# A change to a kernel

A Trainium2 kernel in Tile for eight cores. Each change is traced through the code before it is run; then its result is given, and at the end why.

## The inputs

From the reference program:

~~~python
kernel_name = 'mk_perceiver_d1_seqx_r4_e1e522'
~~~

The reference program's inputs, by name, type and shape, before any split over the cores:

~~~text
x: bfloat16 [64, 64, 256]
ctx_768: bfloat16 [64, 256, 192]
L0_xattn_Wv: bfloat16 [128, 256]
L0_xattn_bv: bfloat16 [128]
L0_xattn_Wt: bfloat16 [128, 192]
L0_xattn_bt: bfloat16 [128]
L0_attn_wq: bfloat16 [256, 256]
L0_attn_bq: bfloat16 [256]
L0_attn_wk: bfloat16 [256, 256]
L0_attn_bk: bfloat16 [256]
L0_attn_wv: bfloat16 [256, 256]
L0_attn_bv: bfloat16 [256]
L0_attn_wo: bfloat16 [256, 256]
L0_attn_bo: bfloat16 [256]
L0_ffn_router_w: bfloat16 [256, 14]
L0_ffn_w1: bfloat16 [14, 256, 512]
L0_ffn_b1: bfloat16 [14, 512]
L0_ffn_w2: bfloat16 [14, 512, 256]
L0_ffn_b2: bfloat16 [14, 256]
~~~

## The kernel

This version passes the check below. Parts that the changes do not touch are left out, as marked.

~~~python
from concourse import bass, mybir
from concourse.libnrt import PhysicalAddress, get_dma_mask_from_physical, logical_to_physical_core_id
BF = mybir.dt.bfloat16
F32 = mybir.dt.float32
I16 = mybir.dt.int16
U32 = mybir.dt.uint32
I32 = mybir.dt.int32
A = mybir.AluOpType
ACTF = mybir.ActivationFunctionType
X = mybir.AxisListType.X
ENG = mybir.EngineType
E = 14
NT = 4
PHASES = (((0, 1, 2, 3), 64, 7),)
PHASE_OF = {t: i for i, (tiles, _, _) in enumerate(PHASES) for t in tiles}
LN_EPS = 1e-5
ARMS = 128
def input_shard_spec():
    ax = ("core_a", "core_b", "hbm")
    return {"x": (ax, None, None), "ctx_768": (ax, None, None)}
HOPS = {"VV": 0.13, "AA": 0.15, "GG": 0.1, "PP": 0.0, "VA": 0.13, "VP": 0.17, "VG": 0.15, "PV": 0.2, "PA": 0.2, "PG": 0.2, "AV": 0.13, "AP": 0.2, "AG": 0.19}
SWITCH = 0.11
LEAD = 0.5
LOAD = 1.3
WINDOW = 0.04
BANKS = 7
FILL = 0.131
TICK = 3.413
BUSY = 1.75
class Bank:
    def __init__(self, shape, dt, name, long=False):
        self.shape, self.dt, self.name, self.long = shape, dt, name, long
        self.ap, self.users = None, 0
    def __getitem__(self, k):
        return self.ap[k]
    def rearrange(self, *a, **k):
        return self.ap.rearrange(*a, **k)
class Op:
    def __init__(self, num, engs, fn, banks, prio, rows, table, lat, cfg):
        self.num, self.engs, self.fn, self.banks, self.prio, self.rows, self.table, self.lat, self.cfg = num, engs, fn, banks, prio, rows, table, lat, cfg
        self.main = min(engs, key=engs.get)
        self.cost = min(engs.values())
        self.preds, self.succs, self.first = set(), [], 0.0
class Sched:
    def __init__(self, avail):
        self.avail = avail
        self.ops, self.writer, self.readers = [], {}, {}
        self.clock0, self.ticks0, self.prio, self.group = {}, {}, 0.0, (0, 0)
    def __call__(self, engs, cost, fn, r=(), w=(), prio=0.0, rows=1.0, table=None, lat=0.0, cfg="f"):
        banks = [b for b in dict.fromkeys((*r, *w)) if isinstance(b, Bank)]
        op = Op(len(self.ops), engs if isinstance(engs, dict) else {engs: cost}, fn, banks, prio + self.prio, rows, table, lat, cfg)
        op.group = self.group
        op.label = str(getattr(w[0], "name", w[0]))
        for b in banks:
            b.users += 1
        for k in r:
            op.first = max(op.first, self.avail.get(k, 0.0))
            if k in self.writer:
                op.preds.add(self.writer[k])
        for k in w:
            op.preds.update(self.readers.pop(k, ()))
            if k in self.writer:
                op.preds.add(self.writer[k])
        for k in r:
            self.readers.setdefault(k, []).append(op)
# ... lines 66 to 69 left out
        for p in op.preds:
            p.succs.append(op)
        self.ops.append(op)
    def plan(self, nudge):
        n = len(self.ops)
        level, end, start, eng_of = [0.0] * n, [None] * n, [0.0] * n, [None] * n
        for o in reversed(self.ops):
            m = 0.0
            for s in o.succs:
                m = max(m, level[s.num] - s.prio - nudge[s.num] + HOPS.get(o.main + s.main, 0.2))
            level[o.num] = o.prio + nudge[o.num] + o.cost + o.lat + m
        free = [(0.0, i) for i in range(BANKS)]
        clock = dict.fromkeys("PAVGXZ", 0.0)
        clock.update(self.clock0)
        ticks, table, cfg, held = dict(self.ticks0), "exp", "f", 0
        users, num = {}, {}
        left = [len(o.preds) for o in self.ops]
        ready, steps = {}, []
        def enter(o):
            est = {}
            for e in o.engs:
                est[e] = max([o.first] + [end[p.num] + HOPS.get(eng_of[p.num] + e, 0.2) for p in o.preds])
            ready[o] = est
        def pe(t, cost, rows):
            tick = int(t / TICK)
            slow = 1.0 if ticks.get(tick - 1, 0.0) >= BUSY else 1.6
            ticks[tick] = ticks.get(tick, 0.0) + rows * cost
            return cost * slow
        for o in self.ops:
            if not left[o.num]:
                enter(o)
        while ready:
            cands, first = {}, {}
            nfree = len(free)
            for o, est in ready.items():
                new = 0
# ... lines 106 to 110 left out
                if new > nfree:
                    continue
                bank_t = free[new - 1][0] + 0.2 if new else 0.0
                best = None
                for e, cost in o.engs.items():
# ... lines 116 to 174 left out
    def tail(self, end):
        store = 0.0
        for f in sorted(end[o.num] for o in self.last):
            store = max(store, f + 2.2) + 1.3
        return store + 2.0
    def emit(self, plan, make_bank, filler, load):
        steps, _, _, num = plan
        for o, e, fill, table in steps:
            if fill:
                filler(fill)
            if table:
                load(table)
            for b in o.banks:
                if b.ap is None:
                    b.ap = make_bank(b, num[b])
            if len(o.engs) > 1:
                o.fn(e)
            else:
                o.fn()
def kernel(tc, ins, outs):
    nc = tc.nc
    V, ACT, PE, GP, SP = nc.vector, nc.scalar, nc.tensor, nc.gpsimd, nc.sync
    out = outs[0][:]
    ins = {k: v[:] for k, v in ins.items()}
# ... lines 199 to 201 left out
    ):
        def sb(shape, dt, name):
            return cst.tile(shape, dt, name=name)
        rot = {}
        def wk(shape, dt, name, t, n=2):
            k = (name, t % n)
            if k not in rot:
                rot[k] = sb(shape, dt, f"{name}_{t % n}")
            return rot[k]
        avail = {"hv": 4.6, "x": 2.9, "xwt": 3.6, "xwv": 4.7, "rows": 6.0, "ident": 1.8}
        for t in range(NT):
            avail[f"ctx{t}"] = 3.6 + 0.65 * t
        for i, nm in enumerate(("wq", "wk", "wv", "wo")):
            avail[nm + "_n"] = 6.6 + 0.4 * i
        junk = sb([128, 256], BF, "junk")
        jp = ps.tile([128, 512], F32, name="jp", tag=f"bank{BANKS}")
        def filler(n):
            for _ in range(n):
                PE.matmul(jp[:, 0:256], junk[:, 0:128], junk[:], start=True, stop=True)
        eng = {"V": V, "A": ACT, "G": GP}
        def cp(e, dst, src):
            if e == "A":
                ACT.copy(dst, src)
            else:
                eng[e].tensor_copy(dst, src)
        def square(e, dst, src):
            if e == "A":
                ACT.activation(dst, src, ACTF.Square)
            else:
                eng[e].tensor_tensor(dst, src, src, A.mult)
        def cpb(e, dst, src, bias):
            if e == "A":
                ACT.activation(dst, src, ACTF.Identity, bias=bias, scale=1.0)
            else:
                eng[e].tensor_scalar(dst, src, bias, None, A.add)
        def load(table):
            ACT.preload_act_table_set({"exp": "natural_log_exp_and_others", "gelu": "gelu_and_others"}[table])
        do = Sched(avail)
# ... lines 240 to 253 left out
        wn_all = sb([128, 4 * 512], BF, "wn_all")
        wn = {}
        for i, nm in enumerate(("wq", "wk", "wv", "wo")):
            wn[nm] = wn_all[:, 512 * i:512 * i + 512].rearrange("p (c d) -> p c d", c=2)
            SP.dma_start(out=wn[nm], in_=ins["L0_attn_" + nm].rearrange("(c p) d -> p c d", p=128))
        rw = sb([128, 2, E], BF, "rw")
        b1n = sb([128, 512], BF, "b1n")
# ... lines 261 to 273 left out
            SP.dma_start(out=w2[:, e], in_=ins["L0_ffn_w2"][e].rearrange("e (k p) f -> p e k f", p=128))
        every = [sb([128, 8, 256], BF, f"every{t}") for t in range(NT)]
        ident = sb([128, 128], BF, "ident")
        iof = sb([128, 128], F32, "iof")
        pcol = sb([128, 1], F32, "pcol")
        rows = sb([4, 128], BF, "rows")
        epsc = sb([128, 1], F32, "epsc")
        vepsc = sb([128, 1], F32, "vepsc")
        tinyc = sb([128, 1], F32, "tinyc")
        ones = sb([128, 128], BF, "ones")
        wtT = sb([128, 4, 128], BF, "wtT")
        hv = sb([128, 8], F32, "hv")
        hm0 = sb([128, 8], F32, "hm0")
        hm = sb([128, 8], F32, "hm")
        bqh = sb([128, 2, 16], BF, "bqh")
        col1 = sb([128, 2], F32, "col1")
        bvrow = sb([128, 256], BF, "bvrow")
        borow = sb([128, 256], BF, "borow")
        wT = {nm: sb([128, 2, 16, 32] if nm in ("wq", "wk") else [128, 2, 256], BF, nm + "T") for nm in wn}
        nmp = [sb([128, 4, 4, 32], BF, f"nmp{t}") for t in range(NT)]
        vz = [[sb([128, 16, 17], BF, f"vz{t}{b}") for b in range(2)] for t in range(NT)]
        upper = sb([128, 128], BF, "upper")
        identf = sb([128, 128], F32, "identf")
        io14 = sb([128, E], F32, "io14")
        ek = sb([128, E], BF, "ek")
        skf = [sb([128, E * n], I16, f"skf{i}") for i, (_, n, _) in enumerate(PHASES)]
        skp = [sb([128, -(-E // (128 // n))], F32, f"skp{i}") for i, (_, n, _) in enumerate(PHASES)]
        ohs = sb([128, E, 64], BF, "ohs")
        x3 = sb([128, NT, 256], F32, "x3")
        wgt = sb([128, NT], F32, "wgt")
        key = sb([128, NT], F32, "key")
        ohp = [sb([128, 128], BF, f"oh{t}") for t in range(NT)]
        oh = [o_[:, 0:E] for o_ in ohp]
        xn3 = [sb([128, 256], BF, f"xn3_{t}") for t in range(NT)]
        perm_all = sb([128, 3, 896], BF, "perm_all")
        perm = [perm_all[:, t] for t in range(3)] + [sb([128, E * PHASES[PHASE_OF[3]][1]], BF, "perm3")[:]]
        keyr = sb([128, NT, 128], I16, "keyr")
# ... lines 311 to 313 left out
        wvT = sb([128, 2, 128], BF, "wvT")
# ... lines 315 to 327 left out
        ):
          with tc.manual_schedule():
            ACT.preload_act_table_set("natural_log_exp_and_others")
            GP.iota(iof[:], [[1, 128]], base=0, channel_multiplier=0, allow_small_or_imprecise_dtypes=True)
            GP.iota(pcol[:], [[1, 1]], base=0, channel_multiplier=1, allow_small_or_imprecise_dtypes=True)
            GP.dma_start(out=rows[0:1, :], in_=ins["L0_xattn_bv"].unsqueeze(0))
            GP.dma_start(out=rows[1:2, :], in_=ins["L0_xattn_bt"].unsqueeze(0))
            GP.dma_start(out=rows[2:4, :], in_=ins["L0_attn_bq"].rearrange("(c p) -> c p", c=2))
            V.memset(junk[:], 0.5)
            V.memset(epsc[:], LN_EPS)
# ... lines 338 to 340 left out
            V.tensor_scalar(ident[:], iof[:], pcol[:], None, A.is_equal)
            for nm in ("wq", "wk"):
                V.memset(wT[nm][:, :, :, 16:32], 0.0)
            GP.iota(hv[:], [[-16, 8]], base=0, channel_multiplier=1, allow_small_or_imprecise_dtypes=True)
            GP.memset(bvrow[:], 0.0)
            GP.memset(borow[:], 0.0)
            GP.dma_start(out=bvrow[0:1, :], in_=ins["L0_attn_bv"].unsqueeze(0))
            GP.dma_start(out=borow[0:1, :], in_=ins["L0_attn_bo"].unsqueeze(0))
            filler(14)
            do.ticks0[0] = 2.0
            do.clock0.update(V=2.3, G=4.9, A=2.9, P=3.4)
            def c_hm():
                V.tensor_scalar(hm0[:], hv[:], 0.0, None, A.is_ge)
                V.scalar_tensor_tensor(hm[:], hv[:], 15.5, hm0[:], A.is_lt, A.mult)
                V.memset(bqh[:], 0.0)
                for i in range(2):
                    V.tensor_reduce(col1[:, i:i + 1], ident.rearrange("p (i d) -> p i d", d=32)[:, :, 16 + i], X, A.add)
            do("V", 0.5, c_hm, r=["ident", "hv"], w=["hm", "bqh", "col1"])
            for t in range(NT):
                do({"G": 0.46, "V": 0.28}, 0, lambda e, t=t: eng[e].memset(nmp[t][:], 0.0), w=[("nmp", t)])
                def c_vz(e, t=t):
                    for b in range(2):
                        eng[e].memset(vz[t][b][:], 0.0)
                        eng[e].memset(vz[t][b][64 * b:64 * b + 64, :, 16:17], 1.0)
                do({"G": 1.05, "V": 0.85}, 0, c_vz, w=[("vz", t)])
            def c_iotas():
                GP.iota(io14[:], [[1, E]], base=0, channel_multiplier=0, allow_small_or_imprecise_dtypes=True)
                GP.memset(ek[:], 0.0)
                GP.iota(ek[0:1, :], [[1024, E]], base=0, channel_multiplier=0, allow_small_or_imprecise_dtypes=True)
                for ph, (_, n, _) in enumerate(PHASES):
                    per = 128 // n
                    for i in range(per):
                        GP.iota(skp[ph][n * i:n * i + n, :], [[1024 * per, -(-E // per)]], base=1024 * i, channel_multiplier=1, allow_small_or_imprecise_dtypes=True)
            do("G", 0.45, c_iotas, w=["io14", "ek", "skp"])
            for t in range(NT):
                do({"G": 0.25, "V": 0.1}, 0, lambda e, t=t: eng[e].memset(ohp[t][:], 0.0), w=[("oh", t)])
            do({"G": 0.58, "V": 0.2}, 0, lambda e: eng[e].tensor_scalar(upper[:], iof[:], pcol[:], None, A.is_gt), w=["upper"])
            do({"G": 0.58, "V": 0.2}, 0, lambda e: eng[e].tensor_scalar(identf[:], iof[:], pcol[:], None, A.is_equal), w=["identf"])
            for i, (_, n, _) in enumerate(PHASES):
                do("G", 0.014 * n, lambda i=i, n=n: GP.iota(skf[i][:], [[1024, E], [1, n]], base=0, channel_multiplier=0, allow_small_or_imprecise_dtypes=True), w=[("skf", i)])
            do("G", 0.87, lambda: GP.tensor_copy(ohs[:], ident[:, 0:E].unsqueeze(2).to_broadcast([128, E, 64])), r=["ident"], w=["ohs"])
            def layernorm(src, dst, nm, t, rk, wkey):
                st = wk([128, 6], F32, "st" + nm, t, 4)
                mv = wk([128, 2], F32, "mv" + nm, t, 4)
                lv = wk([128, 1], F32, "lv" + nm, t, 4)
                rs = wk([128, 1], F32, "rs" + nm, t, 4)
                k = ("ln" + nm, t)
                do("V", 0.33, lambda: V.bn_stats(st[:], src), r=[rk], w=[(k, "st")])
                do("V", 0.08, lambda: V.bn_aggr(mv[:], st[:]), r=[(k, "st")], w=[(k, "mv")])
                do("A", 0.14, lambda: ACT.activation(lv[:], mv[:, 1:2], ACTF.Ln, bias=epsc[:], scale=1.0), r=[(k, "mv")], w=[(k, "lv")], table="exp")
                do("A", 0.14, lambda: ACT.activation(rs[:], lv[:], ACTF.Exp, scale=-0.5), r=[(k, "lv")], w=[(k, "rs")], table="exp")
                nb = wk([128, 1], F32, "nb" + nm, t, 4)
                def apply(e):
                    if e == "A":
                        ACT.activation(nb[:], mv[:, 0:1], ACTF.Copy, scale=-1.0)
                        ACT.activation(nb[:], nb[:], ACTF.Identity, scale=rs[:])
                        ACT.activation(dst, src, ACTF.Identity, bias=nb[:], scale=rs[:])
                    else:
                        eng[e].tensor_scalar(dst, src, mv[:, 0:1], rs[:], A.subtract, A.mult)
                do({"V": 0.26 if nm == "1" else 0.32, "A": 1.06, "G": 0.5}, 0, apply, r=[rk, (k, "mv"), (k, "rs")], w=[wkey])
            pw = Bank([128, 4, 128], BF, "pw")
            def f():
                for i in range(4):
                    PE.transpose(pw[:, i, :], wt_n[:, 128 * i:128 * i + 128], ident[:])
            do("P", 0.33, f, r=["xwt", "ident"], w=[pw])
            do({"V": 0.33, "A": 0.48}, 0, lambda e: cp(e, wtT[:], pw[:]), r=[pw], w=["wtT"])
            pv_ = Bank([128, 3, 128], BF, "pwv")
            def f():
                PE.transpose(pv_[:, 0, :], wv_n[:, 0:128], ident[:])
                PE.transpose(pv_[:, 1, :], wv_n[:, 128:256], ident[:])
            do("P", 0.13, f, r=["xwv", "ident"], w=[pv_])
            do("A", 0.27, lambda: ACT.copy(wvT[:], pv_[:, 0:2, :]), r=[pv_], w=["wvT"])
            pr_ = Bank([128, 4], BF, "prow")
            do("P", 0.03, lambda: PE.transpose(pr_[:], rows[:], ident[0:4, 0:4]), r=["rows", "ident"], w=[pr_], cfg="4")
            do("A", 0.06, lambda: ACT.copy(colb[:], pr_[:]), r=[pr_], w=["colb"])
            def load_w(nm):
                q = Bank([128, 2, 256], BF, "pw_" + nm)
                def f():
                    for k in range(2):
                        for c in range(2):
                            PE.transpose(q[:, k, c * 128:(c + 1) * 128], wn[nm][:, c, k * 128:(k + 1) * 128], ident[:])
                do("P", 0.24, f, r=[nm + "_n", "ident"], w=[q])
                if nm in ("wq", "wk"):
                    for k in range(2):
                        do("A", 0.27, lambda k=k: ACT.copy(wT[nm][:, k, :, 0:16], q[:, k].rearrange("p (h d) -> p h d", d=16)), r=[q], w=[(nm, k)])
                    if nm == "wk":
                        def f():
                            for c in range(2):
                                V.tensor_scalar(bqh[:, c, 8 * c:8 * c + 8], hm[:], colb[:, 2 + c:3 + c], None, A.mult)
                        do("V", 0.25, f, r=["hm", "colb"], w=["bqh"])
                        pb = Bank([128, 2, 16], F32, "pbq")
                        def f():
                            for k in range(2):
                                for c in range(2):
                                    PE.matmul(pb[:, k, :], wn["wk"][:, c, k * 128:(k + 1) * 128], bqh[:, c, :], start=c == 0, stop=c == 1)
                        do("P", 0.12, f, r=["bqh", "wk_n"], w=[pb])
                        do("V", 0.12, lambda: V.tensor_copy(wT["wk"][:, :, :, 17], pb[:]), r=[pb], w=[("wk", 0), ("wk", 1)])
                else:
                    do("A", 0.48, lambda: ACT.copy(wT[nm][:], q[:]), r=[q], w=[(nm, 0), (nm, 1)])
            def vproj(t):
                xn = wk([128, 256], BF, "xn1", t, 4)
                layernorm(xb[:, t, :], xn[:], "1", t, "x", ("xn1", t))
                p = Bank([128, 2, 128], BF, "pxn")
                def f():
                    for k in range(2):
                        PE.transpose(p[:, k, :], xn[:, k * 128:(k + 1) * 128], ident[:])
                do("P", 0.12, f, r=[("xn1", t), "ident"], w=[p])
                xnT = wk([128, 2, 128], BF, "xnT", t, 4)
                do({"V": 0.2, "A": 0.27}, 0, lambda e: cp(e, xnT[:], p[:]), r=[p], w=[("xnT", t)])
                vps = Bank([128, 128], F32, "vps")
                def f():
                    for k in range(2):
                        PE.matmul(vps[:], wvT[:, k, :], xnT[:, k, :], start=k == 0, stop=k == 1)
# ... lines 454 to 456 left out
                do("V", 0.14, lambda: V.tensor_tensor(vsq[:], vT[t][:], vT[t][:], A.mult), r=[("vT", t)], w=[("vsq", t)])
                vp = Bank([128, 1], F32, "vn2p")
                do("P", 0.03, lambda: PE.matmul(vp[:], vsq[:], ones[:, 0:1], start=True, stop=True), r=[("vsq", t)], w=[vp])
                do("V", 0.07, lambda: V.tensor_copy(vn2[t][:], vp[:]), r=[vp], w=[("vn2", t)])
            def xattn(t):
                ctxf = ctxn[t]
                p = Bank([128, 2, 3, 128], BF, "pctx")
                def f():
                    for b in range(2):
                        for i in range(3):
                            lo = 2 * b * 192 + i * 128
                            PE.transpose(p[:, b, i, :], ctxf[:, lo:lo + 128], ident[:])
                do("P", 0.33, f, r=[f"ctx{t}", "ident"], w=[p])
                cT = wk([128, 2, 3, 128], BF, "cT", t)
                do({"V": 0.47, "A": 0.69}, 0, lambda e: cp(e, cT[:], p[:]), r=[p], w=[("cT", t % 2)])
                tp = Bank([128, 2, 2, 128], F32, "tp")
                def f():
                    PE.matmul(tp[:, :, 0, :], wtT[:, 0, :], cT[:, :, 0, :], start=True, stop=False)
                    PE.matmul(tp[:, :, 0, :], wtT[:, 1, :], cT[:, :, 1, :], start=False, stop=True)
                    PE.matmul(tp[:, :, 1, :], wtT[:, 2, :], cT[:, :, 1, :], start=True, stop=False)
                    PE.matmul(tp[:, :, 1, :], wtT[:, 3, :], cT[:, :, 2, :], start=False, stop=True)
# ... lines 478 to 481 left out
                for b in range(2):
# ... lines 483 to 487 left out
                    def f(cs=cs, o=o, b=b):
                        PE.matmul(dp[o, 0, :], vT[t][:, 64 * b:64 * b + 64], tT[:, cs], start=True, stop=True)
                        PE.matmul(dp[o, 1, :], ones[:, 0:64], tsq[:, cs], start=True, stop=True)
                    do("P", 0.2, f, r=[("tsq", t % 2, b), ("tT", t % 2, b), ("vT", t)], w=[dp], lat=0.06, cfg="h")
                lg = wk([128, 256], F32, "lg", t)
                rd = cs_ = lg
                do("A", 0.45, lambda: ACT.activation(lg[:], dp[:, 1, :], ACTF.Ln, bias=tinyc[:], scale=vn2[t][:]), r=[dp, ("vn2", t)], w=[("lg", t % 2)], table="exp")
                do("A", 0.31, lambda: ACT.activation(rd[:], lg[:], ACTF.Exp, scale=-0.5), w=[("lg", t % 2)], table="exp")
                do("V", 0.34, lambda: V.scalar_tensor_tensor(cs_[:], rd[:], 1e8, dp[:, 0, :], A.min, A.mult), r=[dp], w=[("lg", t % 2)])
                do({"G": 0.64, "V": 0.34}, 0, lambda e: eng[e].tensor_tensor(x2[t][:], cs_[:], xb[:, t, :], A.add), r=[("lg", t % 2), "x"], w=[("x2", t)])
            def attn(t):
                t2 = t % 2
# ... lines 500 to 502 left out
                def f():
                    for k in range(2):
                        PE.transpose(px[:, k, :], xn[:, k * 128:(k + 1) * 128], ident[:])
                do("P", 0.13, f, r=[("xn2", t2)], w=[px])
                xT = wk([128, 2, 128], BF, "xn2T", t, 4)
                do({"V": 0.2, "A": 0.27}, 0, lambda e: cp(e, xT[:], px[:]), r=[px], w=[("xn2T", t)])
                pr, qk = {}, {}
                for nm in ("q", "k"):
                    p = pr[nm] = Bank([128, 4, 128], F32, "pj" + nm, long=nm == "q")
                    def f(p=p, nm=nm):
                        w = wT["w" + nm].rearrange("p k h d -> p k (h d)")
                        for c in range(4):
                            for k in range(2):
                                PE.matmul(p[:, c, :], w[:, k, c * 128:(c + 1) * 128], xT[:, k, :], start=c + k == 0, stop=(c == 3 and k == 1))
                    do("P", 0.53, f, r=[("xn2T", t), ("w" + nm, 0), ("w" + nm, 1)], w=[p])
                    qk[nm] = wk([128, 4, 128], BF, nm + "1", t, 4)
                    do({"A": 0.57, "V": 0.66}, 0, lambda e, p=p, nm=nm: cpb(e, qk[nm][:], p[:], col1[:, 1:2] if nm == "q" else col1[:, 0:1]), r=[p, "col1"], w=[(nm + "1", t)])
                q1, kT, n_ = qk["q"], qk["k"], nmp[t]
                pv = Bank([128, 16, 16], F32, "pv")
                def f():
                    PE.matmul(pv[:], ones[:], bvrow[:], start=True, stop=False)
                    for k in range(2):
                        PE.matmul(pv[:], xT[:, k, :], wT["wv"][:, k, :], start=False, stop=k == 1)
                do("P", 0.42, f, r=[("xn2T", t), ("wv", 0)], w=[pv])
                v = wk([128, 16, 16], F32, "v", t, 4)
                do({"A": 0.27, "V": 0.34}, 0, lambda e: cp(e, v[:], pv[:]), r=[pv], w=[("v", t)])
                for i in range(4):
                    r = slice(32 * i, 32 * i + 32)
                    sp = Bank([128, 4, 64], F32, "sp")
                    def f(r=r, sp=sp):
                        for c in range(4):
                            for b in range(2):
                                o = slice(64 * b, 64 * b + 64)
                                PE.matmul(sp[o, c, :], q1[r, c, o], kT[r, c, o], start=True, stop=True)
                    do("P", 0.09, f, r=[("q1", t), ("k1", t)], w=[sp], rows=0.2, lat=0.16, cfg="s")
                    do("V", 0.34, lambda i=i, sp=sp: V.tensor_reduce(n_[:, :, i, 16], sp[:], X, A.max, negate=True), r=[sp], w=[("nmp", t)])
                def f():
                    for c in range(4):
                        PE.matmul(pr["q"][:, c, :], n_[:, c].rearrange("p i d -> p (i d)"), ident[:], start=False, stop=True, skip_group_check=True)
                do("P", 0.28, f, r=[("nmp", t)], w=[pr["q"]])
                q2 = wk([128, 4, 128], BF, "q2", t)
                do({"A": 0.57, "V": 0.66}, 0, lambda e: cpb(e, q2[:], pr["q"][:], col1[:, 1:2]), r=[pr["q"]], w=[("q2", t2)])
                vz0, vz1 = vz[t]
                for b in range(2):
                    o = slice(64 * b, 64 * b + 64)
                    do({"G": 0.36, "V": 0.2, "A": 0.3}, 0, lambda e, o=o, b=b: cp(e, vz[t][b][o, :, 0:16], v[o]), r=[("v", t)], w=[("vz", t)])
                vv = wk([128, 16, 16], F32, "vv", t)
                do({"G": 0.69, "V": 0.34, "A": 0.3}, 0, lambda e: square(e, vv[:], v[:]), r=[("v", t)], w=[("vv", t2)])
                vn = wk([128, 16], F32, "vn", t)
                rvn = wk([128, 16], F32, "rvn", t)
                do("V", 0.35, lambda: V.tensor_reduce(vn[:], vv[:], X, A.add), r=[("vv", t2)], w=[("vn", t2)])
                def f(e):
                    if e == "A":
                        ACT.activation(rvn[:], vn[:], ACTF.Identity, bias=vepsc[:], scale=1.0)
                    else:
                        eng[e].tensor_scalar(rvn[:], vn[:], 1e-8, None, A.add)
                do({"V": 0.07, "A": 0.1, "G": 0.2}, 0, f, r=[("vn", t2)], w=[("vne", t2)])
                do("V", 0.09, lambda: V.reciprocal(rvn[:], rvn[:]), r=[("vne", t2)], w=[("rvn", t2)])
                op = Bank([128, 16, 17], F32, "op", long=True)
                PT = wk([128, 4, 4, 64], BF, "PT", t, 4)
                for i in range(4):
                    r = slice(32 * i, 32 * i + 32)
                    st = Bank([128, 4, 64], F32, "st")
                    def f(r=r, st=st):
                        for c in range(4):
                            for b in range(2):
                                o = slice(64 * b, 64 * b + 64)
                                PE.matmul(st[o, c, :], kT[r, c, o], q2[r, c, o], start=True, stop=True)
                    do("P", 0.09, f, r=[("k1", t), ("q2", t2)], w=[st], rows=0.2, lat=0.16, cfg="s")
                    do("A", 0.27, lambda i=i, st=st: ACT.activation(PT[:, i], st[:], ACTF.Exp, scale=0.25), r=[st], w=[("PT", t, i)], table="exp")
                    def f(i=i):
                        for c in range(4):
                            h = 4 * c + i
                            for b in range(2):
                                PE.matmul(op[64 * b:64 * b + 64, h, :], PT[:, i, c, :], (vz0, vz1)[b][:, h, :], start=True, stop=True)
                    do("P", 0.17, f, r=[("PT", t, i), ("vz", t)], w=[op, ("av", t)], rows=0.2, cfg="h")
                ov = wk([128, 16, 16], F32, "ov", t)
                al = wk([128, 16], F32, "al", t)
                rs = wk([128, 16], F32, "rs", t)
                w_ = wk([128, 16, 16], F32, "w_", t)
                u_ = ov
                o_ = wk([128, 16, 16], BF, "o_", t)
                do("V", 0.34, lambda: V.tensor_tensor(ov[:], op[:, :, 0:16], v[:], A.mult), r=[op, ("v", t)], w=[("ov", t2)])
                do("V", 0.34, lambda: V.tensor_reduce(al[:], ov[:], X, A.add), r=[("ov", t2)], w=[("al0", t2)])
                do("V", 0.08, lambda: V.tensor_tensor(al[:], al[:], rvn[:], A.mult), r=[("al0", t2), ("rvn", t2)], w=[("al", t2)])
                do({"G": 0.58, "V": 0.34}, 0, lambda e: eng[e].tensor_tensor(w_[:], v[:], al.unsqueeze(2).to_broadcast([128, 16, 16]), A.mult), r=[("al", t2), ("v", t)], w=[("w_", t2)])
                do("V", 0.17, lambda: V.reciprocal(rs[:], op[:, :, 16]), r=[op], w=[("rs", t2)])
                do("V", 0.34, lambda: V.tensor_tensor(u_[:], op[:, :, 0:16], w_[:], A.subtract), r=[op, ("w_", t2)], w=[("u_", t2), ("ov", t2)])
                do({"V": 0.34, "G": 0.58}, 0, lambda e: eng[e].tensor_tensor(o_[:], u_[:], rs.unsqueeze(2).to_broadcast([128, 16, 16]), A.mult), r=[("u_", t2), ("ov", t2), ("rs", t2)], w=[("o_", t2)])
                of = o_.rearrange("p a b -> p (a b)")
                po = Bank([128, 2, 128], BF, "poT")
                def f():
                    for k in range(2):
                        PE.transpose(po[:, k, :], of[:, k * 128:(k + 1) * 128], ident[:])
                do("P", 0.13, f, r=[("o_", t2)], w=[po])
                oT = wk([128, 2, 128], BF, "oT", t)
                do({"A": 0.27, "V": 0.2}, 0, lambda e: cp(e, oT[:], po[:]), r=[po], w=[("oT", t2)])
                pw_ = Bank([128, 256], F32, "pwo")
                def f():
                    PE.matmul(pw_[:], ones[:], borow[:], start=True, stop=False)
                    for k in range(2):
                        PE.matmul(pw_[:], oT[:, k, :], wT["wo"][:, k, :], start=False, stop=k == 1)
                do("P", 0.42, f, r=[("oT", t2), ("wo", 0)], w=[pw_])
                do("V", 0.34, lambda: V.tensor_tensor(x3[:, t, :], pw_[:], x2[t][:], A.add), r=[pw_, ("x2", t)], w=[("x3", t)])
                layernorm(x3[:, t, :], xn3[t][:], "3", t, ("x3", t), ("xn3", t))
            def route(t):
                t2 = t % 2
                px = Bank([128, 2, 128], BF, "pxn3")
                def f():
                    for k in range(2):
                        PE.transpose(px[:, k, :], xn3[t][:, k * 128:(k + 1) * 128], ident[:])
                do("P", 0.13, f, r=[("xn3", t)], w=[px])
                xT = wk([128, 2, 128], BF, "x3T", t)
                do({"A": 0.27, "V": 0.2}, 0, lambda e: cp(e, xT[:], px[:]), r=[px], w=[("x3T", t2)])
                pl = Bank([128, E], F32, "plg")
                def f():
                    for k in range(2):
                        PE.matmul(pl[:], xT[:, k, :], rw[:, k, :], start=k == 0, stop=k == 1)
# ... lines 621 to 624 left out
                ngm = wk([128, 1], F32, "ngm", t)
                do({"V": 0.07, "A": 0.1}, 0, lambda e: cp(e, lgs[:], pl[:]), r=[pl], w=[("lgs", t2)])
                do("V", 0.09, lambda: V.max(mx[:], lgs[:]), r=[("lgs", t2)], w=[("mx", t2)])
                do("V", 0.09, lambda: V.max_index(ix[:], mx[:], lgs[:]), r=[("lgs", t2), ("mx", t2)], w=[("ix", t2)])
                do("V", 0.14, lambda: V.tensor_scalar(oh[t], io14[:], ix[:, 0:1], None, A.is_equal), r=[("ix", t2), "io14"], w=[("oh", t)])
                do({"V": 0.07, "G": 0.2}, 0, lambda e: eng[e].tensor_scalar(ngm[:], mx[:, 0:1], -1.0, None, A.mult), r=[("mx", t2)], w=[("ngm", t2)])
                pc = Bank([128, E], F32, "pcum")
                ph = PHASE_OF[t]
                before = [u for u in PHASES[ph][0] if u < t]
                def f():
                    PE.matmul(pc[:], ones[:], ek[:], start=True, stop=False)
                    for u in before:
                        PE.matmul(pc[:], ones[:], oh[u], start=False, stop=False)
                    PE.matmul(pc[:], upper[:], oh[t], start=False, stop=True)
                do("P", 0.12, f, r=[("oh", u) for u in before + [t]] + ["ek", "upper"], w=[pc])
                kk = wk([128, E], F32, "kk", t)
                do("V", 0.09, lambda: V.scalar_tensor_tensor(kk[:], pc[:], 0.0, oh[t], A.add, A.mult, accum_out=key[:, t:t + 1]), r=[pc, ("oh", t)], w=[("key", t)])
                do("V", 0.37, lambda: V.tensor_scalar(perm[t], skf[ph][:], key[:, t:t + 1], None, A.is_equal), r=[("key", t), ("skf", ph)], w=[("perm", t)])
                ex = wk([128, E], F32, "ex", t)
                sm = wk([128, 1], F32, "sm", t)
                do("A", 0.29, lambda: ACT.activation(ex[:], lgs[:], ACTF.Exp, bias=ngm[:], scale=1.0, accum_out=sm[:]), r=[("lgs", t2), ("ngm", t2)], w=[("sm", t2)], table="exp")
                do("V", 0.08, lambda: V.reciprocal(wgt[:, t:t + 1], sm[:]), r=[("sm", t2)], w=[("wgt", t)])
                kb = wk([128, 128], F32, "kb", t)
                do({"G": 0.35, "V": 0.2}, 0, lambda e: eng[e].tensor_scalar(kb[:], iof[:], 0.0, key[:, t:t + 1], A.mult, A.add), r=[("key", t)], w=[("kb", t2)])
                pk = Bank([128, 128], F32, "pkey")
                do("P", 0.13, lambda: PE.transpose(pk[:], kb[:], identf[:]), r=[("kb", t2), "identf"], w=[pk])
                do({"A": 0.16, "V": 0.2}, 0, lambda e: cp(e, keyr[:, t, :], pk[:]), r=[pk], w=[("keyr", t)])
            for t in range(NT):
                do.group = ("vproj", t)
                vproj(t)
            for t in range(NT):
# ... lines 656 to 658 left out
                if t == 0:
                    do.group = ("load", 0)
                    for nm in wn:
                        load_w(nm)
            for t in range(NT):
# ... lines 664 to 672 left out
            def moe(ph):
# ... lines 674 to 683 left out
                def f():
                    for i, t in enumerate(tiles):
                        PE.transpose(pt[:, 128 * i:128 * i + 128], ohp[t][:], ident[:])
                do("P", 0.06 * len(tiles), f, r=[("oh", t) for t in tiles], w=[pt])
# ... lines 688 to 690 left out
                def f():
                    for t in tiles:
                        PE.matmul(pn[0:1, :], ones[:, 0:1], oh[t], start=t == tiles[0], stop=t == tiles[-1])
                do("P", 0.1, f, r=[("oh", t) for t in tiles], w=[pn], prio=10.0, cfg="c")
                do("V", 0.1, lambda: V.tensor_reduce(cnt[:], pn[0:1, :], X, A.max), r=[pn], w=["cnt"], prio=10.0)
# ... lines 696 to 701 left out
                            do("P", 0.24, lambda p=p, t=t, k=k, gs=gs: PE.matmul(p[:], xn3[t][:, k * 128:(k + 1) * 128], perm[t][:, gs], start=t == tiles[0], stop=t == tiles[-1]),
                               r=[("xn3", t), ("perm", t), ("av", tiles[-1])], w=[p])
                        do({"V": 0.53, "A": 0.43}, 0, lambda e, p=p, k=k, gs=gs: cp(e, xsT[ph][:, k, gs], p[:]), r=[p], w=[("xsT", ph, k, g)] + own_ctx)
                        own_ctx = []
                for g in range(nb):
                    for f_ in range(4):
                        p = Bank([128, per_bank, n], F32, "ph")
                        do("P", 0.23, lambda p=p, f_=f_, g=g: PE.matmul(p[:], b1n[:, f_ * 128:(f_ + 1) * 128], ohs[:, per_bank * g:per_bank * g + per_bank, 0:n], start=True, stop=False),
                           r=["b1n", "ohs", ("av", tiles[-1])] + [("perm", tiles[-1])] * (f_ + 4 * g > 3), w=[p])
                        def f(p=p, f_=f_, g=g):
                            for i in range(per_bank):
                                e = per_bank * g + i
                                for k in range(2):
                                    PE.matmul(p[:, i, :], w1[:, e, k, f_ * 128:(f_ + 1) * 128], xsT[ph][:, k, e * n:(e + 1) * n], start=False, stop=(i == per_bank - 1 and k == 1))
                        do("P", 0.033 * 2 * per_bank, f, r=[("xsT", ph, 0, g), ("xsT", ph, 1, g)], w=[p])
                        do("A", 0.43, lambda p=p, f_=f_, g=g: ACT.activation(hid[ph][:, f_, g * cols:(g + 1) * cols], p.rearrange("p a b -> p (a b)"), ACTF.Gelu), r=[p], w=[("hid", ph, f_, g)], table="gelu")
                for s in range(ns):
                    do("V", 0.06 + 0.05 * len(tiles), lambda s=s: V.tensor_scalar(permT[ph][:, s, :], keyf[:, toks], skp[ph][:, s:s + 1], None, A.is_equal),
                       r=[("keyr", t) for t in tiles] + ["skp"], w=[("permT", ph, s)] + own_wn)
                    own_wn = []
                rows = [min(128, n * (E - per * s)) for s in range(ns)]
                for s in range(ns):
                    p = Bank([128, 256], F32, "py")
                    experts = range(per * s, min(E, per * s + per))
                    def f(p=p, experts=experts):
                        for f_ in range(4):
                            for i, e in enumerate(experts):
                                PE.matmul(p[n * i:n * i + n, :], hid[ph][:, f_, e * n:(e + 1) * n], w2[:, e, f_, :], start=f_ == 0, stop=f_ == 3)
                    do("P", 0.52, f, r=[("hid", ph, f_, g) for f_ in range(4) for g in sorted({e // per_bank for e in experts})], w=[p], cfg="h")
                    do({"A": 0.27, "V": 0.34}, 0, lambda e, p=p, s=s: cp(e, y[ph][0:rows[s], s, :], p[0:rows[s], :]), r=[p, ("permT", ph, 0)], w=[("y", ph, s)])
                do("X", 0.3, lambda: overflow(ph), r=["gate"] + [("keyr", t) for t in tiles] + [("wgt", t) for t in tiles] + [("xsT", ph, k, g) for k in range(2) for g in range(nb)],
                   w=[("x3", t) for t in tiles] + ctx_keys, prio=10.0)
                for t in tiles:
# ... lines 735 to 738 left out
                    for ss in (range(0, 3), range(3, min(6, ns)), range(6, ns)):
                        if not ss:
                            continue
                        def f(p=p, pts=pts, ss=ss):
                            for s in ss:
                                PE.matmul(p[:], permT[ph][0:rows[s], s, pts], y[ph][0:rows[s], s, :], start=False, stop=s == ns - 1)
                        do("P", 0.131 * len(ss), f, r=[("permT", ph, s) for s in ss] + [("y", ph, s) for s in ss], w=[p], prio=0.3 * (NT - t))
                    do("V", 0.4, lambda p=p, t=t: V.scalar_tensor_tensor(fin[t][:], p[:], wgt[:, t:t + 1], x3[:, t, :], A.mult, A.add), r=[p, ("wgt", t), ("x3", t)], w=[("fin", t)])
            def overflow(ph):
                tiles, n, per_bank = PHASES[ph]
# ... lines 749 to 755 left out
                with tc.If(most > n):
                    V.tensor_copy(keyb[:], key[:])
                    V.tensor_copy(skpb[:], skp[ph][:, 0:1])
                    with tc.For_i(n, most, n):
                        V.tensor_scalar(keyb[:], keyb[:], -float(n), None, A.add)
                        V.tensor_scalar(skpb[:], skpb[:], float(n), None, A.add)
                        with tc.For_i(0, E, 1) as e:
                            for t in tiles:
# ... lines 764 to 771 left out
                                PE.matmul(h, b1n[:, f_ * 128:(f_ + 1) * 128], ohs[:, bass.ds(e, 1), :].rearrange("p a s -> p (a s)"), start=True, stop=False)
                                for k in range(2):
                                    PE.matmul(h, w1[:, bass.ds(e, 1), k, f_ * 128:(f_ + 1) * 128].rearrange("p a f -> p (a f)"), fx[:, k], start=False, stop=k == 1)
                            ACT.activation(fh, jp[:, 128:128 + 4 * n].rearrange("p (f s) -> p f s", f=4), ACTF.Gelu)
                            for f_ in range(4):
                                PE.matmul(jp[0:n, 0:256], fh[:, f_], w2[:, bass.ds(e, 1), f_, :].rearrange("p a d -> p (a d)"), start=f_ == 0, stop=f_ == 3)
                            V.tensor_copy(fy[0:n], jp[0:n, 0:256])
                            for t in tiles:
                                h = jp[:, 256 * (t % 2):256 * (t % 2) + 256]
                                PE.matmul(h, fT[0:n, t], fy[0:n], start=True, stop=True)
                                V.scalar_tensor_tensor(x3[:, t, :], h, wgt[:, t:t + 1], x3[:, t, :], A.mult, A.add)
                            V.tensor_scalar(keyb[:], keyb[:], -1024.0, None, A.add)
                            V.tensor_scalar(skpb[:], skpb[:], 1024.0, None, A.add)
                        V.tensor_scalar(keyb[:], keyb[:], 1024.0 * E, None, A.add)
                        V.tensor_scalar(skpb[:], skpb[:], -1024.0 * E, None, A.add)
            for ph in range(len(PHASES)):
                moe(ph)
            do.last = [do.writer[("fin", t)] for t in range(NT)]
            nudge = [0.0] * len(do.ops)
            plan = do.plan(nudge)
            print('TAIL', do.tail(plan[2]), [round(plan[2][o.num], 2) for o in do.last], len(do.ops), file=__import__('sys').stderr)
            do.emit(plan, lambda b, i: ps.tile(b.shape, b.dt, name=b.name, tag=f"bank{i}"), filler, load)
          dst = out.rearrange("b s d -> (b s) d").rearrange("(r t p) d -> p r t d", r=8, t=NT)
          for arm in tc.SwitchCoreId([ENG.Pool, ENG.SP], n=ARMS):
                base = arm.logical - arm.logical % 8
                rank = arm.logical - base
                def phys(r):
                    return logical_to_physical_core_id(base + r, arm.node_id_4, trn_type="TRN2")
                if rank == 0:
                    cc.wait_entry_barrier(synchronizes=[e_[:] for e_ in every])
                    inc = sum(get_dma_mask_from_physical(phys(r), phys(0)).bit_count() for r in range(1, 8))
                    for t in range(NT):
                        cc.wait_inc(cc.sems[t], inc, acquire=[every[t][:]])
                    for t in range(NT):
                        SP.dma_start(out=dst[:, 0, t], in_=fin[t][:])
                        SP.dma_start(out=dst[:, 1:8, t], in_=every[t][:, 1:8])
                else:
                    to = PhysicalAddress.from_phys(phys(0), node_id=arm.node_id_4)
                    for t in range(NT):
# ... lines 811 to 813 left out
~~~

## The check

Each version is built for the chip and then run in the instruction-level simulator with its race detector on. The run must end, and the outputs must be finite and agree with the reference within bounds. A version can fail by a data race, a semaphore race, a deadlock, NaN or inf, wrong values, a read of memory that it has not written, or a refusal by the build. The simulator fills memory that was never written with NaN and refuses most reads of bytes that still belong to an earlier tile. Tile gives a tile its slot at its first write; tiles of one tag take their slots in the order in which the code first writes them, while other ready work may be reordered; a deadlock over slots is found when the kernel is built.

## Change 1, to the kernel above

~~~diff
--- before.py
+++ after.py
@@ -289,7 +289,7 @@
         col1 = sb([128, 2], F32, "col1")
         bvrow = sb([128, 256], BF, "bvrow")
         borow = sb([128, 256], BF, "borow")
-        wT = {nm: sb([128, 2, 16, 32] if nm in ("wq", "wk") else [128, 2, 256], BF, nm + "T") for nm in wn}
+        wT = {nm: sb([128, 2, 16, 32] if nm in ("wq", "wk") else [128, 2, 256], BF, nm + "_T") for nm in wn}
         nmp = [sb([128, 4, 4, 32], BF, f"nmp{t}") for t in range(NT)]
         vz = [[sb([128, 16, 17], BF, f"vz{t}{b}") for b in range(2)] for t in range(NT)]
         upper = sb([128, 128], BF, "upper")
@@ -357,12 +357,12 @@
                     V.tensor_reduce(col1[:, i:i + 1], ident.rearrange("p (i d) -> p i d", d=32)[:, :, 16 + i], X, A.add)
             do("V", 0.5, c_hm, r=["ident", "hv"], w=["hm", "bqh", "col1"])
             for t in range(NT):
-                do({"G": 0.46, "V": 0.28}, 0, lambda e, t=t: eng[e].memset(nmp[t][:], 0.0), w=[("nmp", t)])
+                do({"G": 0.46, "V": 0.28}, 0, lambda e, t=t: eng[e].memset(nmp[t][:], 0.0), w=[("nmp", t, i) for i in range(4)])
                 def c_vz(e, t=t):
                     for b in range(2):
                         eng[e].memset(vz[t][b][:], 0.0)
                         eng[e].memset(vz[t][b][64 * b:64 * b + 64, :, 16:17], 1.0)
-                do({"G": 1.05, "V": 0.85}, 0, c_vz, w=[("vz", t)])
+                do({"G": 1.05, "V": 0.85}, 0, c_vz, w=[("vz", t, 0), ("vz", t, 1)])
             def c_iotas():
                 GP.iota(io14[:], [[1, E]], base=0, channel_multiplier=0, allow_small_or_imprecise_dtypes=True)
                 GP.memset(ek[:], 0.0)
@@ -397,7 +397,7 @@
                         ACT.activation(dst, src, ACTF.Identity, bias=nb[:], scale=rs[:])
                     else:
                         eng[e].tensor_scalar(dst, src, mv[:, 0:1], rs[:], A.subtract, A.mult)
-                do({"V": 0.26 if nm == "1" else 0.32, "A": 1.06, "G": 0.5}, 0, apply, r=[rk, (k, "mv"), (k, "rs")], w=[wkey])
+                do({"V": 0.26 if nm == "1" else 0.32, "A": 1.06}, 0, apply, r=[rk, (k, "mv"), (k, "rs")], w=[wkey])
             pw = Bank([128, 4, 128], BF, "pw")
             def f():
                 for i in range(4):
@@ -535,17 +535,17 @@
                                 o = slice(64 * b, 64 * b + 64)
                                 PE.matmul(sp[o, c, :], q1[r, c, o], kT[r, c, o], start=True, stop=True)
                     do("P", 0.09, f, r=[("q1", t), ("k1", t)], w=[sp], rows=0.2, lat=0.16, cfg="s")
-                    do("V", 0.34, lambda i=i, sp=sp: V.tensor_reduce(n_[:, :, i, 16], sp[:], X, A.max, negate=True), r=[sp], w=[("nmp", t)])
+                    do("V", 0.34, lambda i=i, sp=sp: V.tensor_reduce(n_[:, :, i, 16], sp[:], X, A.max, negate=True), r=[sp], w=[("nmp", t, i)])
                 def f():
                     for c in range(4):
                         PE.matmul(pr["q"][:, c, :], n_[:, c].rearrange("p i d -> p (i d)"), ident[:], start=False, stop=True, skip_group_check=True)
-                do("P", 0.28, f, r=[("nmp", t)], w=[pr["q"]])
+                do("P", 0.28, f, r=[("nmp", t, i) for i in range(4)], w=[pr["q"]])
                 q2 = wk([128, 4, 128], BF, "q2", t)
                 do({"A": 0.57, "V": 0.66}, 0, lambda e: cpb(e, q2[:], pr["q"][:], col1[:, 1:2]), r=[pr["q"]], w=[("q2", t2)])
                 vz0, vz1 = vz[t]
                 for b in range(2):
                     o = slice(64 * b, 64 * b + 64)
-                    do({"G": 0.36, "V": 0.2, "A": 0.3}, 0, lambda e, o=o, b=b: cp(e, vz[t][b][o, :, 0:16], v[o]), r=[("v", t)], w=[("vz", t)])
+                    do({"G": 0.36, "V": 0.2, "A": 0.3}, 0, lambda e, o=o, b=b: cp(e, vz[t][b][o, :, 0:16], v[o]), r=[("v", t)], w=[("vz", t, b)])
                 vv = wk([128, 16, 16], F32, "vv", t)
                 do({"G": 0.69, "V": 0.34, "A": 0.3}, 0, lambda e: square(e, vv[:], v[:]), r=[("v", t)], w=[("vv", t2)])
                 vn = wk([128, 16], F32, "vn", t)
@@ -556,8 +556,8 @@
                         ACT.activation(rvn[:], vn[:], ACTF.Identity, bias=vepsc[:], scale=1.0)
                     else:
                         eng[e].tensor_scalar(rvn[:], vn[:], 1e-8, None, A.add)
-                do({"V": 0.07, "A": 0.1, "G": 0.2}, 0, f, r=[("vn", t2)], w=[("vne", t2)])
-                do("V", 0.09, lambda: V.reciprocal(rvn[:], rvn[:]), r=[("vne", t2)], w=[("rvn", t2)])
+                do({"V": 0.07, "A": 0.2, "G": 0.2}, 0, f, r=[("vn", t2)], w=[("vne", t2), ("rvn", t2)])
+                do("V", 0.17, lambda: V.reciprocal(rvn[:], rvn[:]), r=[("vne", t2)], w=[("rvn", t2)])
                 op = Bank([128, 16, 17], F32, "op", long=True)
                 PT = wk([128, 4, 4, 64], BF, "PT", t, 4)
                 for i in range(4):
@@ -575,7 +575,7 @@
                             h = 4 * c + i
                             for b in range(2):
                                 PE.matmul(op[64 * b:64 * b + 64, h, :], PT[:, i, c, :], (vz0, vz1)[b][:, h, :], start=True, stop=True)
-                    do("P", 0.17, f, r=[("PT", t, i), ("vz", t)], w=[op, ("av", t)], rows=0.2, cfg="h")
+                    do("P", 0.17, f, r=[("PT", t, i), ("vz", t, 0), ("vz", t, 1)], w=[op, ("av", t)], rows=0.2, cfg="h")
                 ov = wk([128, 16, 16], F32, "ov", t)
                 al = wk([128, 16], F32, "al", t)
                 rs = wk([128, 16], F32, "rs", t)
@@ -583,7 +583,7 @@
                 u_ = ov
                 o_ = wk([128, 16, 16], BF, "o_", t)
                 do("V", 0.34, lambda: V.tensor_tensor(ov[:], op[:, :, 0:16], v[:], A.mult), r=[op, ("v", t)], w=[("ov", t2)])
-                do("V", 0.34, lambda: V.tensor_reduce(al[:], ov[:], X, A.add), r=[("ov", t2)], w=[("al0", t2)])
+                do("V", 0.34, lambda: V.tensor_reduce(al[:], ov[:], X, A.add), r=[("ov", t2)], w=[("al0", t2), ("al", t2)])
                 do("V", 0.08, lambda: V.tensor_tensor(al[:], al[:], rvn[:], A.mult), r=[("al0", t2), ("rvn", t2)], w=[("al", t2)])
                 do({"G": 0.58, "V": 0.34}, 0, lambda e: eng[e].tensor_tensor(w_[:], v[:], al.unsqueeze(2).to_broadcast([128, 16, 16]), A.mult), r=[("al", t2), ("v", t)], w=[("w_", t2)])
                 do("V", 0.17, lambda: V.reciprocal(rs[:], op[:, :, 16]), r=[op], w=[("rs", t2)])
~~~

### Trace

1. Hunks in the diff's order.
 a. `wT` tiles: the name goes from `nm + "T"` to `nm + "_T"`. Shapes are unchanged.
 b. The `nmp` memset now writes four keys `("nmp", t, i)`. The `c_vz` memset writes `("vz", t, 0)` and `("vz", t, 1)`.
 c. `layernorm`'s `apply` loses engine G.
 d. The `tensor_reduce` into `n_[:, :, i, 16]` writes `("nmp", t, i)`, and the PE op that reads `n_` reads all four.
 e. The copies into `vz[t][b]` write `("vz", t, b)`.
 f. The `vn + 1e-8` op also writes key `("rvn", t2)`, and two costs change.
 g. The `op` matmuls read both `vz` keys.
 h. The `al` reduction also writes key `("al", t2)`.

2. What the keys do. `Sched.__call__` builds `preds`: for a read, `op.preds.add(self.writer[k])`; for a write, the popped readers and the previous writer. `emit` then issues the instructions in plan order, and Tile derives its waits from the accesses in that order. A wrong key would therefore put a read before its write in emission order, giving stale or unwritten data. Lines 66 to 69, where the writer is presumably recorded, are left out. The printed lines use `do.writer[("fin", t)]`, so a writer is kept per key.

3. Hunk a. Is there a collision of names? Before, `wT["wv"]` was named `wvT`, the same as `wvT = sb([128, 2, 128], BF, "wvT")`. Afterwards the four are `wq_T`, `wk_T`, `wv_T` and `wo_T`. The rotating names have the form `{name}_{t % n}`, ending in a digit, and `wn` views use one tile `wn_all`. No printed name equals a new one. All uses go through the dict `wT[nm]`, never through the string. If the old name meant one shared slot, separating them costs at most 2·256·2 = 1024 bytes per partition. The growth is small and the total cannot be formed from the printed lines. The rename separates two tiles and joins none.

4. Hunks b and d, `nmp`. Is any byte of `n_` readable before its memset? For t = 0 the memset op becomes writer of (nmp,0,0) to (nmp,0,3). The reduction i = 0 writes (nmp,0,0), so its preds hold the memset and `sp`'s matmul op. The cases i = 1 and i = 3 go the same way with their own key. The PE op has `r=[("nmp", t, i) for i in range(4)]`, so its preds include the four reductions, each behind the memset. All 128 columns of every `c` are then written, since the memset covers the whole tile.
 May the reductions now swap? Reduction i writes only column 16 of block i, so the four are disjoint and any order gives the same bytes. All are on V. No other printed op names `("nmp", t)`.

5. Do the swapped reductions harm PSUM slots? Each `sp` Bank is written by its matmul op and read by its own reduction, through the Bank key. Dropping the chain over i removes a constraint, so a bank can be released earlier and never needs a later one first. The bank choice itself is partly left out in `plan`, but the tiles are made in emission order by `make_bank(b, num[b])`.

6. Hunks b, e and g, `vz`. `c_vz` writes both tiles fully with zeros, then the ones in column 16 of the half 64·b. It is writer of both keys. Copy b = 0 goes to `vz[t][0][0:64, :, 0:16]`, copy b = 1 to `vz[t][1][64:128, :, 0:16]`. These are separate tiles `vz{t}0` and `vz{t}1`, so two engines may run them side by side. The source `v` is read by both under `("v", t)`. The consumer reads `(vz0, vz1)[b][:, h, :]` under both keys, so it has both copies as preds, in each of the four i trips. Nothing printed still reads the two-element `("vz", t)`, and every op that touches these tiles has been converted.

7. Hunk c. With G gone the dict has two entries, so `if len(o.engs) > 1: o.fn(e)` still passes `e`. On V the `tensor_scalar` computes (src − mean)·rs. On A the three activations form −mean, then −mean·rs, then src·rs + nb, the same value. `nb` is written by the first activation before the second reads it. In-place use of `nb` on ACT is ordered by Tile's own tracking. `nb` has four slots by t, hence no reuse across t within one `nm`. SBUF operands and [128,1] scale and bias are legal for ScalarE; the Trainium skill states that scale and bias may be per-partition pointer operands applied before the lookup. The op has no `table`, and Copy and Identity are the cheap functions the skill says are filler in every set.

8. Hunk f, slots of `rvn`. `rvn = wk([128, 16], F32, "rvn", t)` has n = 2, so t = 0 and t = 2 share bytes. The add at t = 2 writes `rvn` in place, and the reader of t = 0 is `V.tensor_tensor(al[:], al[:], rvn[:], A.mult)` with `r=[..., ("rvn", t2)]`. With the new key that reader is popped into the preds of the t = 2 add, so the clobber is excluded. Then the reciprocal has preds from `("vne", t2)` and from the `("rvn", t2)` writer, both the same add; a set keeps one. At t = 0 there is no earlier writer and the add is free. `op.label` takes `w[0]`, still the `vne` tuple. The multiply's writer for `rvn` is the reciprocal, created later than the add, so it sees the reciprocal value.

9. Hunk h, `al`. The tile has two slots. At t = 2 the reduction overwrites slot 0, last read by the `w_` op of t = 0 under `("al", t2)`. The new write key pops that reader. The multiply then reads `al0` (the reduction) and writes `al`, whose previous writer is the same reduction. `w_` of t = 2 reads `("al", t2)`, whose writer is the multiply. No op lists one key both as read and write, so no op becomes its own pred here.

10. Could the added edges form a cycle, or starve the planner of its seven banks? Preds come only from ops already created, so the graph has no cycle. For banks: `op` of t is freed by `ov`, `rs` and `u_`, and `u_` needs `w_`, which needs `al`. The new edges make `al` of t = 2 await ops of t = 0. But `ov` at t = 2 already awaited t = 0's last `("ov", 0)` reader, the `o_` op, which comes after `w_` and `u_` of t = 0. So the holding time of `op` at t = 2 already depended on that tile's completion, and the reduction follows `ov`. The `rvn` edge ends at t = 0's multiply, which lies before that `o_` op too. No new bank-holding wait arises. The handling of `long` and `held` is left out and is not guessed at.

11. Does a different plan expose another two-slot buffer? `vv`, `vn`, `q2`, `w_`, `rs`, `o_` and `oT` are each written and read under their `t2` keys in the printed lines; `v`, `PT`, `xn2T`, `q1` and `k1` have four slots. `vn` is read by the add under `("vn", t2)`, and the reciprocal touches only `rvn`. Lines 500 to 502 of `attn` are left out.

12. Weighing. The hunks either split a key into disjoint parts with every printed reader converted, or add missing write-after-read edges. The riskiest access is the PE read of `n_` with the reductions unchained, closed by `r=[("nmp", t, i) for i in range(4)]`. What remains is a planner effect in unseen lines. The forecast is that the version should pass.

Verdict before the run: it passes the check (chance of passing: 91 in 100).

### Result

The version passed the check.

## Why change 1 passed

A near version deadlocked:

~~~text
concourse.bass_interp.DeadlockException: Deadlock detected!
Tile wvT_166 (needed by I-613, InstTensorCopy from kernel.py::474) is waiting for a slot of tag 'wvT' (without tag= or offset=, a tile's tag is its name) of pool 'cst' (bufs=1); all of that tag's slots are held by wvT_206.
Tile dp_628 (needed by I-629, InstMatmult from kernel.py::524) is waiting for a slot of tag 'bank0' of pool 'ps' (bufs=1); all of that tag's slots are held by pw_wv_602.
If the tiles on a line above must be live at the same time, raise bufs= for their tag or give some of them another tag.
[cut]
~~~

From that version to this one (the hunks that bear on the fault; 6 others are left out):

~~~diff
--- before.py
+++ after.py
@@ -28,39 +28,4 @@
 TICK = 3.413
 BUSY = 1.75
-NUDGE = {0: 0.3, 1: -8.6, 2: -36.3, 3: -0.3, 4: 1.8, 5: 4.1, 6: -4.0, 7: 0.6, 8: 0.4, 9: 3.3, 10: 1.4, 12: -5.4, 13: -2.1, 14: 13.5, 15: 1.9, 16: 1.3,
-    17: 0.3, 19: 7.8, 20: 1.0, 21: 1.0, 22: 16.4, 23: -3.2, 24: -4.0, 25: 2.3, 26: 21.8, 27: -4.0, 28: -1.7, 29: 2.3, 30: 28.1, 31: 2.5, 33: -1.9, 34:
-    1.6, 35: -2.4, 36: -2.0, 37: -2.0, 38: 0.6, 39: -2.3, 40: 1.3, 41: 8.3, 42: 8.0, 43: 4.8, 44: 6.2, 45: -0.4, 46: -3.1, 47: -6.1, 48: -0.8, 49:
-    -3.2, 50: -2.9, 51: -4.1, 52: 0.9, 53: -14.4, 54: -3.1, 55: 4.3, 56: -1.7, 57: 5.7, 58: 5.3, 59: -16.4, 60: 3.3, 61: 12.7, 62: 0.3, 65: 8.8, 66:
-    1.5, 67: 30.2, 68: 3.4, 69: 8.5, 70: 0.4, 71: 14.6, 72: 2.3, 73: 2.0, 74: 1.3, 75: 7.7, 76: 38.4, 77: 5.4, 78: 18.4, 79: 0.7, 80: -0.3, 81: 2.5,
-    82: 0.3, 83: 10.3, 84: 4.2, 85: -0.4, 86: 5.5, 87: 4.0, 88: 1.1, 90: -9.2, 91: 0.2, 92: -1.1, 93: 10.6, 94: 1.8, 95: 0.1, 96: -22.5, 97: 0.6, 98:
-    -0.9, 99: 0.3, 101: -2.0, 102: -16.5, 103: -5.5, 104: -1.7, 105: -4.2, 106: -12.3, 107: 10.2, 108: -8.5, 109: -2.8, 110: 2.8, 111: -11.3, 113:
-    2.5, 114: 10.4, 115: -13.5, 116: -4.8, 117: -10.9, 118: -1.6, 119: 0.6, 120: -8.8, 121: -4.7, 122: 13.6, 123: 5.3, 124: 5.3, 125: -0.7, 126: 0.9,
-    127: 0.6, 128: 14.5, 129: 0.3, 130: 5.1, 131: 0.4, 132: 5.9, 133: 12.2, 134: 7.6, 135: -9.1, 136: 1.6, 137: 1.1, 138: -0.8, 139: -5.8, 140: 2.1,
-    141: 7.0, 142: -1.1, 143: -1.2, 144: -2.7, 145: 3.6, 146: 10.7, 147: -3.0, 148: -2.9, 149: 6.5, 150: 15.0, 151: 3.5, 152: 8.9, 153: 12.2, 154:
-    4.7, 155: 3.5, 156: -2.8, 157: 0.2, 158: -0.6, 160: -5.6, 161: -16.3, 162: -9.8, 163: 20.4, 164: 3.0, 165: -0.3, 166: -6.2, 167: -2.6, 168: -14.5,
-    169: 1.5, 170: 6.9, 171: -1.7, 172: -20.3, 173: -0.1, 174: 13.9, 175: 4.8, 176: 1.1, 177: 0.5, 179: 6.3, 180: -0.3, 181: 3.3, 182: 6.3, 183: -0.9,
-    185: -13.5, 187: -4.1, 188: -0.4, 190: 1.0, 191: 2.0, 192: 0.4, 193: 5.4, 194: 9.5, 195: -0.9, 197: -0.3, 198: 6.4, 199: 1.5, 200: 5.5, 201: 2.3,
-    202: 0.3, 203: 0.6, 204: -2.1, 205: 0.3, 206: -0.5, 207: -0.3, 208: 0.6, 209: 3.4, 210: 6.6, 211: -1.5, 212: 6.2, 213: -10.5, 214: 13.5, 215: 4.8,
-    217: 12.8, 218: 10.9, 219: 14.4, 220: 3.2, 222: -1.8, 223: 19.0, 224: -0.2, 225: -4.7, 226: -4.5, 227: -2.2, 228: -0.1, 229: -4.6, 230: -6.8, 231:
-    -0.3, 232: 16.6, 233: -0.8, 234: 0.7, 235: -1.2, 236: -1.4, 237: -7.8, 238: -0.3, 239: -1.1, 240: 0.1, 242: -10.3, 243: -5.3, 244: -11.9, 245:
-    2.1, 246: 10.2, 247: 6.4, 248: -4.0, 249: 4.6, 250: 0.5, 251: -2.4, 252: 0.1, 253: 0.9, 254: 0.9, 256: 0.8, 257: 7.2, 258: 16.6, 260: -4.2, 262:
-    21.2, 263: -1.1, 264: -3.2, 265: -3.9, 266: -0.5, 267: 4.1, 268: 0.9, 269: 2.9, 270: -3.4, 271: -2.2, 272: 1.5, 274: 0.1, 275: 1.8, 276: 7.8, 277:
-    -1.6, 279: 4.8, 280: 42.3, 281: 0.8, 282: -2.4, 283: 0.9, 284: 8.2, 285: -5.7, 287: 8.5, 288: 9.8, 289: 10.8, 291: 10.2, 292: 23.0, 293: 0.6, 294:
-    17.1, 295: 2.2, 296: 2.6, 297: 38.7, 298: 11.7, 300: 1.1, 301: 1.0, 302: 2.7, 304: -0.6, 305: -8.1, 308: 4.8, 309: 1.9, 310: 5.8, 311: 0.6, 312:
-    4.3, 313: -0.8, 314: 0.3, 315: 10.7, 316: -7.1, 317: 3.6, 318: -0.5, 319: 14.0, 321: 16.1, 322: -0.5, 323: 15.5, 324: -0.5, 325: 0.8, 326: -7.7,
-    327: -3.9, 328: -8.0, 329: -8.9, 330: -11.3, 331: -0.8, 332: 0.2, 333: -0.4, 335: -6.9, 336: -4.9, 337: -5.1, 338: -1.8, 339: -6.7, 340: -0.9,
-    341: 6.3, 343: 6.6, 345: 3.9, 346: 1.8, 347: 6.3, 348: 7.6, 349: 1.9, 350: 6.0, 351: 0.4, 352: 15.5, 353: -0.1, 354: -3.2, 355: -12.1, 356: 3.4,
-    357: -5.3, 358: 1.2, 359: -0.3, 360: -0.3, 361: -3.5, 362: -13.3, 363: 0.7, 364: 1.1, 366: -2.5, 367: 0.4, 368: -18.9, 369: 4.3, 370: 3.8, 371:
-    -0.7, 372: 13.8, 373: -9.6, 374: 2.4, 375: -50.6, 376: -1.0, 377: -0.7, 378: -52.2, 379: -0.7, 380: 0.2, 382: -2.7, 384: 0.9, 385: -5.6, 386:
-    -0.4, 387: 8.5, 388: -1.3, 389: -6.1, 390: 7.8, 391: 0.7, 392: -1.2, 393: 0.8, 394: -10.7, 395: 0.7, 396: -17.7, 397: 2.7, 398: -1.2, 399: 0.5,
-    400: 0.5, 401: 3.1, 402: -5.5, 403: 1.9, 404: -0.6, 405: 1.6, 406: 0.9, 407: -7.5, 408: -1.5, 409: 1.0, 410: 1.6, 411: 27.2, 412: 3.1, 413: 7.8,
-    414: -6.3, 415: 0.2, 416: -0.7, 417: -21.7, 418: -0.4, 419: 0.6, 420: -23.2, 421: -3.7, 422: 5.0, 423: 13.9, 424: -4.4, 425: -1.8, 426: -2.7, 427:
-    -33.2, 428: -7.2, 429: 11.3, 430: -0.2, 431: 7.7, 432: 2.1, 433: 2.1, 434: -11.9, 435: -3.3, 436: 2.3, 437: 7.7, 438: 6.1, 439: 2.3, 440: 3.7,
-    441: 10.0, 442: -0.1, 443: 1.7, 444: -11.0, 445: -26.6, 446: -1.1, 447: -2.7, 448: 2.2, 449: 1.9, 450: -16.1, 451: -0.6, 452: -1.6, 453: -1.8,
-    454: -0.9, 455: -3.6, 456: 6.9, 457: -13.4, 459: 6.1, 460: -11.3, 461: 4.3, 462: -1.6, 463: 14.0, 464: 9.6, 465: 4.2, 467: -5.3, 468: -6.6, 469:
-    -0.4, 470: -5.5, 471: 4.6, 472: -19.0, 473: -3.8, 474: 0.9, 475: -6.0, 476: 5.1, 477: 1.3, 478: 3.5, 479: 2.9, 480: -0.6, 481: -0.4, 482: -3.0,
-    483: 2.4, 484: 1.2, 485: 0.1, 486: 1.2, 487: -11.8, 488: -4.2, 489: 2.5, 490: -5.8, 491: -14.8, 492: 2.3, 493: -4.4, 494: 0.8, 495: 0.3, 496: 0.3,
-    497: -9.0, 498: -10.5, 499: 6.9, 500: -10.6, 501: 13.9, 502: 2.0, 503: 0.5, 504: 3.3, 505: 10.7, 506: 10.0, 507: 16.5, 508: 5.0, 509: -0.4, 510:
-    2.0, 512: -5.2, 513: -1.3, 514: 0.8, 515: -13.5, 516: -4.9, 517: -10.1, 518: -10.0, 519: 1.1}
 class Bank:
     def __init__(self, shape, dt, name, long=False):
@@ -325,5 +290,5 @@
         bvrow = sb([128, 256], BF, "bvrow")
         borow = sb([128, 256], BF, "borow")
-        wT = {nm: sb([128, 2, 16, 32] if nm in ("wq", "wk") else [128, 2, 256], BF, nm + "T") for nm in wn}
+        wT = {nm: sb([128, 2, 16, 32] if nm in ("wq", "wk") else [128, 2, 256], BF, nm + "_T") for nm in wn}
         nmp = [sb([128, 4, 4, 32], BF, f"nmp{t}") for t in range(NT)]
         vz = [[sb([128, 16, 17], BF, f"vz{t}{b}") for b in range(2)] for t in range(NT)]
@@ -823,5 +788,5 @@
                 moe(ph)
             do.last = [do.writer[("fin", t)] for t in range(NT)]
-            nudge = [NUDGE.get(i, 0.0) for i in range(len(do.ops))]
+            nudge = [0.0] * len(do.ops)
             plan = do.plan(nudge)
             print('TAIL', do.tail(plan[2]), [round(plan[2][o.num], 2) for o in do.last], len(do.ops), file=__import__('sys').stderr)
~~~

The place closest to breaking was the slot of `wT["wv"]`. Under `nm + "T"` its name is `wvT`, the same as `wvT = sb([128, 2, 128], BF, "wvT")`. The message states the rule: without `tag=` or `offset=`, a tile's tag is its name, and pool `cst` has `bufs=1`, so the two tiles share one slot. In the near version a copy needed `wvT_166` while `wvT_206` held it. `dp_628` waited for bank0, held by `pw_wv_602`, whose reader is `ACT.copy(wT[nm][:], q[:])`. Likely the cycle closes because a later `vproj` matmul reading `wvT` was emitted behind the `dp` matmul; the cut message does not name that link.

`nm + "_T"` gives each tile its own tag, so this wait cannot arise in any plan. The kernel before the change had the same collision and passed with `nudge = [0.0]`; likely its plan emitted the last read of `wvT` before that copy. The near version's `NUDGE` table likely moved the order. Six other hunks between the near version and this one are left out, and no printed run isolates the rename from the zeroed nudges: not run. The split keys stay sound because every printed reader lists all parts. A deadlock at build gives no program, so nothing reached a chip.

The trace in hindsight. The forecast was right. Step 3 decided it: it saw that `wT["wv"]` shared the name `wvT` and that the rename "separates two tiles and joins none". It weighed that only as space and did not follow the shared slot to a deadlock; step 12 instead named the read of `n_` as riskiest. Two sentences are loose, and the verdict rests on neither. Step 8 says that the add "writes `rvn` in place", but it reads `vn` and writes `rvn`; only the reciprocal is in place. Step 12's summary of the hunks as split keys or added edges leaves out the rename and the engine dropped from `apply`. Steps 2, 5, 10 and 11 touched left-out lines and said so. The pass settles, for the build and simulator, the doubts of steps 10 and 12 about planner effects in unseen lines.

To carry over. When a computed tile name or an emission plan changes in Tile, expand every name and check for two live tiles with one tag in a `bufs=1` pool: such a collision can pass under one order and deadlock under another.
